# A change to a kernel

A Trainium2 kernel in raw Bass. Each change is traced through the code before it is run; then its result is given, and at the end why.

## The inputs

From the reference program:

~~~python
kernel_name = 'mk_lm_tower_d2_tok_ids256_r4_5f1791'
~~~

The reference program's inputs, by name, type and shape:

~~~text
x: int32 [128, 128]
fside_BS_outcomes: float32 [128, 128]
fside_BS_timestamps: float32 [128, 128]
L0_tok_h_q: float32 [25000, 64]
L0_tok_W_o: float32 [1]
L0_tok_W_dt: float32 [1]
L0_tok_W_proj_w: float32 [64, 66]
L0_tok_W_proj_b: float32 [64]
L0_tok_ln_g: float32 [64]
L0_tok_ln_b: float32 [64]
L0_attn_E: float32 [64, 256]
L0_attn_Dx: float32 [256, 64]
L0_attn_Dy: float32 [256, 64]
L0_ffn_gamma: float32 [64]
L0_ffn_beta: float32 [64]
L0_ffn_Wr: float32 [64, 8]
L0_ffn_br: float32 [8]
L0_ffn_W1: float32 [8, 64, 128]
L0_ffn_b1: float32 [8, 128]
L0_ffn_W2: float32 [8, 128, 64]
L0_ffn_b2: float32 [8, 64]
L1_attn_Wq: float32 [64, 64]
L1_attn_bq: float32 [64]
L1_attn_Wk: float32 [64, 64]
L1_attn_bk: float32 [64]
L1_attn_Wv: float32 [64, 64]
L1_attn_bv: float32 [64]
L1_attn_Wo: float32 [64, 64]
L1_attn_bo: float32 [64]
L1_ffn_Wg: float32 [64, 8]
L1_ffn_bg: float32 [8]
L1_ffn_W1: float32 [8, 64, 256]
L1_ffn_b1: float32 [8, 256]
L1_ffn_W2: float32 [8, 256, 64]
L1_ffn_b2: float32 [8, 64]
~~~

## The kernel

This version passes the check below. Parts that the changes do not touch are left out, as marked.

~~~python
from contextlib import ExitStack
import concourse.bass as bass
from concourse import mybir
ALU = mybir.AluOpType
ACT = mybir.ActivationFunctionType
AX = mybir.AxisListType
F32 = mybir.dt.float32
F32R = mybir.dt.float32r
I32 = mybir.dt.int32
U32 = mybir.dt.uint32
P = 128
G = 4
D = 64
N = 256
NCH = N // P
NE = 8
GT = G * P
EPS = 1e-5
DECAY = 0.97
TINY = 1e-12
LAYERS = 2
class Order:
    def __init__(self, eng, sem):
        self.eng, self.sem, self.n = eng, sem, 0
    def one(self):
        self.n += 1
        return 1
    def restart(self):
        if self.n:
            self.eng.wait_ge(self.sem, self.n)
            self.eng.sem_clear(self.sem)
            self.n = 0
class Weights:
    pass
def tower(nc, a, out):
    B = a["x"].shape[0]
    NG = B // G
    TOK = B * P
    NQ = a["L0_tok_h_q"].shape[0]
    H1 = a["L1_ffn_W1"].shape[2]
    ctx = ExitStack()
    with ctx:
        def sb(name, shape, dt=F32):
            return ctx.enter_context(nc.sbuf_tensor(name, shape, dt))
        def ps(name, shape):
            return ctx.enter_context(nc.psum_tensor(name, shape, F32))
        def sem(name):
            return ctx.enter_context(nc.semaphore(name))
        w = Weights()
        w.h_all = sb("h_all", [P, B, D])
        w.gates = [nc.dram_tensor(f"gates{layer}", (NE, TOK), F32).ap() for layer in range(2)]
# ... lines 52 to 68 left out
        w.f0_wr, w.f0_br = sb("f0_wr", [P, NE]), sb("f0_br", [P, NE])
        C1 = H1 // P
        w.f1_w1_hi, w.f1_w1_lo = sb("f1_w1_hi", [P, NE * H1], F32R), sb("f1_w1_lo", [P, NE * H1], F32R)
        w.f1_w2 = sb("f1_w2", [P, NE, C1, D])
        w.f1_b1 = sb("f1_b1", [P, NE, C1])
# ... lines 74 to 83 left out
        with ExitStack() as stage:
            _layer0(nc, a, w, NG, stage, None if LAYERS == 2 else out)
        if LAYERS == 2:
            nc.all_engine_barrier()
            with ExitStack() as stage:
                _layer1(nc, a, w, NG, stage, out)
def _setup(nc, a, w, B, NQ, stage):
    def sb(name, shape, dt=F32):
        return stage.enter_context(nc.sbuf_tensor(name, shape, dt))
    def sem(name):
        return stage.enter_context(nc.semaphore(name))
    bank = [stage.enter_context(nc.psum_tensor(f"st_bank{i}", [P, 512], F32)) for i in range(7)]
# ... lines 96 to 119 left out
    def row(ap, n):
        return ap.rearrange("(o d) -> o d", o=1).broadcast_to([n, ap.shape[0]])
    def col(ap):
        return ap.rearrange("(d o) -> d o", o=1)
# ... lines 124 to 165 left out
    ALL = 16 * len(loads)
    with nc.Block() as block:
        @block.sync
        def _(sp):
            with nc.allow_non_contiguous_dma(reason="small weights, once"):
                for dst, src in loads[0::2]:
                    sp.dma_start(dst, src).then_inc(loaded, 16)
# ... lines 173 to 220 left out
        def _(act):
            with nc.allow_non_contiguous_dma(reason="small weights, once"):
                for dst, src in loads[1::2]:
                    act.dma_start(dst, src).then_inc(loaded, 16)
            act.wait_ge(moved, 1)
            own = Order(act, a_order)
            nc.scalar.activation(logt[:], bank[6][:, 2 * P:3 * P], ACT.Abs).then_inc(a_order, own.one())
            act.wait_ge(a_order, own.n)
            nc.scalar.activation(w.feat_all[:, :, 1], logt[:], ACT.Ln, bias=1.0).then_inc(a_order, own.one())
            act.wait_ge(a_order, own.n)
            nc.scalar.activation(logt[:, 0:1], logt[:, 0:1], ACT.Copy).then_inc(made, 1)
# ... lines 232 to 278 left out
K = 8
def turns(eng, steps, NG, own, late=()):
    lanes = -(-steps // K)
    first = lanes - 1 + (lanes - 1) % 2
    def iteration(it, odd):
        for slot in range(K):
            for lane in sorted(range(lanes), key=lambda lane: (lane * K + slot in late, -lane)):
                g = it - lane
                if lane * K + slot < steps and not (isinstance(g, int) and not 0 <= g < NG):
                    yield lane * K + slot, g, (odd + lane) % 2
        own.restart()
    for it in range(first):
        yield from iteration(it, it % 2)
    with eng.Fori(first // 2, NG // 2) as pair:
        for u in range(2):
            yield from iteration(pair * 2 + u, u)
    for it in range(NG, NG + lanes - 1):
        yield from iteration(it, it % 2)
def some(count):
    return not (isinstance(count, int) and count <= 0)
def held(eng, value):
    return value if isinstance(value, int) else eng.snap(value)
def parity_count(g, q, each):
    return each * (g // 2 + 1) if isinstance(g, int) else g * (each // 2) + (each - q * (each // 2))
def wide(ap, n):
    return ap.unsqueeze(2).to_broadcast([ap.shape[0], ap.shape[1], n])
def rows(ap, n):
    return ap.unsqueeze(1).to_broadcast([ap.shape[0], n, ap.shape[1]])
(GATHER, _1, T1, PROJ, Z1, STATS2, E2, D2,
 T2, _9, U, _11, S, _13, R, _15,
 GRAM, _17, A, Z3, D3, T3, _22, Y,
 _24, V, H1, STATS5, V5, Z5, D5, T4,
 GATE, W, _34, WT, F0, F1, _38, F2,
 F2A, F3, F3A, F4, SUM, _45, TF) = range(47)
def _layer0(nc, a, w, NG, stage, out):
    def sb(name, shape, dt=F32):
        return stage.enter_context(nc.sbuf_tensor(name, shape, dt))
    def ps(name, shape):
        return stage.enter_context(nc.psum_tensor(name, shape, F32))
    def sem(name):
        return stage.enter_context(nc.semaphore(name))
    xin = [sb(f"xin{q}", [P, G, D + 4]) for q in range(2)]
    idx_g = sb("idx_g", [P, 2, G], I32)
    xt = sb("xt", [D + 3, GT])
    st = {k: sb(f"st{k}", [P, G, 2]) for k in range(1, 6)}
    bn = {k: sb(f"bn{k}", [P, G, 6]) for k in range(1, 6)}
    ve = {k: sb(f"ve{k}", [P, G]) for k in range(1, 6)}
    rs = {k: sb(f"rs{k}", [P, G]) for k in range(1, 6)}
    nb = {k: sb(f"nb{k}", [P, G]) for k in range(1, 6)}
    z = {k: sb(f"z{k}", [P, G, D]) for k in range(1, 6)}
    vn = {k: sb(f"vn{k}", [P, G]) for k in (2, 5)}
    rn = {k: sb(f"rn{k}", [P, G]) for k in (2, 5)}
    rr5 = sb("rr5", [P, G])
    zg = sb("zg", [P, G, D])
    h0 = sb("h0", [P, G, D])
    h1 = sb("h1", [P, G, D])
    lnv = [sb(f"lnv{q}", [P, G, D]) for q in range(2)]
    split = {k: sb(f"split{k}", [P, G, 2 * D], F32R) for k in (2, 3, 5)}
    et_in = sb("et_in", [P, GT], F32R)
    at_in = sb("at_in", [P, GT], F32R)
    xs = [sb(f"xs{q}", [P, GT], F32R) for q in range(2)]
    u = sb("u", [P, NCH, GT])
    m_c, r_c, s_c = (sb(n, [G, P]) for n in ("m_c", "r_c", "s_c"))
    sig = sb("sig", [G, P + 1])
    ab = sb("ab", [P, GT])
    d_in = sb("d_in", [P, NCH, GT])
    x = [sb(f"x{q}", [P, NCH, GT]) for q in range(2)]
    pm = sb("pm", [P, GT])
    y = sb("y", [P, NCH, GT])
    logits, top = sb("logits", [P, G, NE]), sb("top", [P, G, NE])
    ix, ixf = sb("ix", [P, G, NE], U32), sb("ixf", [P, G, 2])
    gap, th, wt2 = sb("gap", [P, G]), sb("th", [P, G]), sb("wt2", [P, G, 2])
    eq = sb("eq", [P, 2, G, NE])
    gate = sb("gate", [P, G, NE])
    gt = sb("gt", [G * NE, P])
    wb = [sb(f"wb{q}", [P, NE // 2, GT]) for q in range(2)]
    hid = sb("hid", [P, 2, 2, GT])
    part = sb("part", [P, 2, GT])
    acc = [sb(f"acc{q}", [P, GT]) for q in range(2)]
    p_t, p_tm, p_gr = ps("p_t", [P, 512]), ps("p_tm", [P, 2 * G, D]), ps("p_gr", [P, 512])
    p_u, p_h, p_y = ps("p_u", [P, NCH, GT]), ps("p_h", [P, 2, GT]), ps("p_y", [P, GT])
    gathered = [sem(f"gathered{q}") for q in range(2)]
    idx_ready, feat_ready = sem("idx_ready"), sem("feat_ready")
    t1_ready, xt_ready, proj_ready = sem("t1_ready"), sem("xt_ready"), sem("proj_ready")
    stats = {k: sem(f"stats{k}") for k in range(1, 6)}
    rstd = {k: sem(f"rstd{k}") for k in range(1, 6)}
    bias = {k: sem(f"bias{k}") for k in range(1, 6)}
    z_ready = {k: sem(f"z_ready{k}") for k in range(1, 6)}
    vn_ready = {k: sem(f"vn_ready{k}") for k in (2, 5)}
    rn_ready = {k: sem(f"rn_ready{k}") for k in (2, 5)}
    h0_ready, lnv_ready = sem("h0_ready"), sem("lnv_ready")
    split_ready = {k: sem(f"split_ready{k}") for k in (2, 3, 5)}
    t_ready = {k: sem(f"t_ready{k}") for k in (2, 3, 5)}
    in_ready = {k: sem(f"in_ready{k}") for k in (2, 3, 5)}
    u_psum, u_ready = sem("u_psum"), sem("u_ready")
    s_ready, r_ready, r_psum, ab_ready = sem("s_ready"), sem("r_ready"), sem("r_psum"), sem("ab_ready")
    x_ready, gram_ready, pm_ready, a_ready = sem("x_ready"), sem("gram_ready"), sem("pm_ready"), sem("a_ready")
    y_psum, y_ready, v_ready, h1_ready = sem("y_psum"), sem("y_ready"), sem("v_ready"), sem("h1_ready")
    logit_psum, gap_ready, th_ready = sem("logit_psum"), sem("gap_ready"), sem("th_ready")
    gate_ready, gt_psum, gt_stored = sem("gate_ready"), sem("gt_psum"), sem("gt_stored")
    wb_loaded = [sem(f"wb_loaded{q}") for q in range(2)]
    up_psum, hid_ready, down_psum = sem("up_psum"), sem("hid_ready"), sem("down_psum")
    part_ready, acc_ready, tf_ready, h2_ready = sem("part_ready"), sem("acc_ready"), sem("tf_ready"), sem("h2_ready")
    d_own, a_own, p_own, t_own, s_own = sem("d_own"), sem("a_own"), sem("p_own"), sem("t_own"), sem("s_own")
    ones_ready = sem("ones_ready")
    stored = sem("stored")
    NPAIR = NE // 2
    def ahead(g, n):
        return min(g + n, NG) if isinstance(g, int) else g + n
    def seqs(g):
        return w.h_all[:, bass.ds(g * G, G), :]
    with nc.Block() as block:
        @block.gpsimd
        def _(pool):
            own = Order(pool, p_own)
            for q in range(2):
                last = nc.gpsimd.memset(xin[q][:, :, D + 2:D + 4], 1.0)
            last.then_inc(ones_ready, 1)
            def power(k, src):
                nc.gpsimd.tensor_tensor(ve[k][:], src, w.eps[:], ALU.add).then_inc(p_own, own.one())
                pool.wait_ge(p_own, own.n)
            for step, g, q in turns(pool, TF + 1, NG, own):
                if step == GATHER:
                    if some(g - 1):
                        pool.wait_ge(t1_ready, g - 1)
                    nc.gpsimd.tensor_copy(idx_g[:, q, :], w.idx_all[:, bass.ds(g * G, G)]).then_inc(p_own, own.one())
                    nc.gpsimd.tensor_copy(xin[q][:, :, D:D + 2],
                                          w.feat_all[:, bass.ds(g * G, G), :]).then_inc(feat_ready, 1)
                    pool.wait_ge(p_own, own.n)
                    for j in range(G):
                        nc.gpsimd.indirect_dma_start(
                            out=xin[q][:, j, 0:D], out_offset=None, in_=a["L0_tok_h_q"],
                            in_offset=bass.IndirectOffsetOnAxis(ap=idx_g[:, q, j:j + 1], axis=0),
                        ).then_inc(gathered[q], 16)
                if step in (PROJ, STATS2, A, V, STATS5):
                    k = {PROJ: 1, STATS2: 2, A: 3, V: 4, STATS5: 5}[step]
                    pool.wait_ge(stats[k], g + 1)
                    power(k, st[k][:, :, 1])
                    nc.gpsimd.tensor_tensor(rs[k][:], ve[k][:], w.mhalf[:], ALU.pow).then_inc(rstd[k], 1)
                if step == Z1:
                    pool.wait_ge(z_ready[1], g + 1)
                    nc.gpsimd.tensor_tensor(zg[:], z[1][:], rows(w.lng[:], G), ALU.mult).then_inc(p_own, own.one())
                    pool.wait_ge(p_own, own.n)
                    nc.gpsimd.tensor_tensor(h0[:], zg[:], rows(w.lnb[:], G), ALU.add).then_inc(h0_ready, 1)
                if step in (E2, V5):
                    k = {E2: 2, V5: 5}[step]
                    pool.wait_ge(vn_ready[k], g + 1)
                    power(k, vn[k][:])
                    nc.gpsimd.tensor_tensor(rn[k][:], ve[k][:], w.mhalf[:], ALU.pow).then_inc(rn_ready[k], 1)
                if step == T2:
                    pool.wait_ge(z_ready[2], g + 1)
                    pool.wait_ge(rn_ready[2], g + 1)
                    nc.gpsimd.tensor_tensor(lnv[q][:], z[2][:], wide(rn[2][:], D), ALU.mult).then_inc(lnv_ready, 1)
                if step in (F2A, F3A, SUM):
                    p = {F2A: 1, F3A: 2, SUM: 3}[step]
                    pool.wait_ge(part_ready, g * NPAIR + (p + 1))
                    if p > 1:
                        pool.wait_ge(acc_ready, g * (NPAIR - 1) + (p - 1))
                    nc.gpsimd.tensor_tensor(acc[q][:], acc[q][:], part[:, p % 2, :], ALU.add).then_inc(acc_ready, 1)
        @block.tensor
        def _(pe):
            own = Order(pe, t_own)
            def transposes(src, width):
                for j in range(G):
                    last = nc.tensor.transpose(p_t[0:width, j * P:(j + 1) * P], src(j), w.ident[:])
                return last
            def stacked(dst, hi, lo, moving):
                nc.tensor.matmul(dst, hi, moving, start=True, stop=False)
                return nc.tensor.matmul(dst, lo, moving, start=False, stop=True)
            def down(g, p):
                pe.wait_ge(hid_ready, g * NE + (2 * p + 2))
                if some(g * NPAIR + p):
                    pe.wait_ge(part_ready, g * NPAIR + p)
                for half in range(2):
                    last = nc.tensor.matmul(p_y[half * D:half * D + D, :], w.f0_w2[:, 2 * p + half, 0, :],
                                            hid[:, p % 2, half, :], start=True, stop=True)
                last.then_inc(down_psum, 1)
            pe.wait_ge(ones_ready, 1)
            for step, g, q in turns(pe, TF + 1, NG, own, late=(WT, PROJ)):
                if step == T1:
                    pe.wait_ge(gathered[q], parity_count(g, q, 16 * G))
                    pe.wait_ge(feat_ready, g + 1)
                    transposes(lambda j: xin[q][:, j, 0:D + 3], D + 3).then_inc(t1_ready, 1)
                if step == PROJ:
                    pe.wait_ge(xt_ready, g + 1)
                    if some(g - 2):
                        pe.wait_ge(z_ready[4], g - 2)
                    for j in range(G):
                        last = nc.tensor.matmul(p_tm[:, j, :], xt[:, j * P:(j + 1) * P], w.wproj[:],
                                                start=True, stop=True)
                    last.then_inc(proj_ready, 1)
                if step in (T2, T3, T4):
                    k = {T2: 2, T3: 3, T4: 5}[step]
                    pe.wait_ge(split_ready[k], g + 1)
                    if step == T4:
                        pe.wait_ge(in_ready[3], ahead(g, 2))
                        if some(g - 1):
                            pe.wait_ge(h2_ready, g - 1)
                    transposes(lambda j: split[k][:, j, :].bitcast(F32), P).then_inc(t_ready[k], 1)
                if step == U:
                    pe.wait_ge(in_ready[2], g + 1)
                    for c in range(NCH):
                        cols = slice(c * P, (c + 1) * P)
                        last = stacked(p_u[:, c, :], w.dx_hi[:, cols], w.dx_lo[:, cols], et_in[:])
                    last.then_inc(u_psum, 1)
                if step == S:
                    pe.wait_ge(u_ready, g + 1)
                    for j in range(G):
                        for c in range(NCH):
                            last = nc.tensor.matmul(p_u[0:G, 0, 0:P], w.sel_in[:, j, :], u[:, c, j * P:(j + 1) * P],
                                                    start=(j + c == 0), stop=(j == G - 1 and c == NCH - 1))
                    last.then_inc(s_ready, 1)
                if step == R:
                    pe.wait_ge(r_ready, g + 1)
                    for j in range(G):
                        last = nc.tensor.matmul(p_gr[:, j * P:(j + 1) * P], w.sel_out[:, j, :], r_c[:],
                                                start=True, stop=True)
                    last.then_inc(r_psum, 1)
                if step == GRAM:
                    pe.wait_ge(x_ready, g + 1)
                    for j in range(G):
                        tile = slice(j * P, (j + 1) * P)
                        for c in range(NCH):
                            last = nc.tensor.matmul(p_gr[:, tile], x[q][:, c, tile], x[q][:, c, tile],
                                                    start=(c == 0), stop=(c == NCH - 1))
                    last.then_inc(gram_ready, 1)
                if step == A:
                    pe.wait_ge(pm_ready, g + 1)
                    pe.wait_ge(lnv_ready, g + 1)
                    for j in range(G):
                        last = nc.tensor.matmul(p_gr[:, j * D:(j + 1) * D], pm[:, j * P:(j + 1) * P], lnv[q][:, j, :],
                                                start=True, stop=True)
                    last.then_inc(a_ready, 1)
                if step == Y:
                    pe.wait_ge(in_ready[3], g + 1)
                    for c in range(NCH):
                        cols = slice(c * P, (c + 1) * P)
                        last = stacked(p_u[:, c, :], w.dy_hi[:, cols], w.dy_lo[:, cols], at_in[:])
                    last.then_inc(y_psum, 1)
                if step == V:
                    pe.wait_ge(y_ready, g + 1)
                    if some(g):
                        pe.wait_ge(gap_ready, g)
                    for j in range(G):
                        for c in range(NCH):
                            last = nc.tensor.matmul(p_tm[:, j, :], y[:, c, j * P:(j + 1) * P], w.et[:, c, :],
                                                    start=(c == 0), stop=(c == NCH - 1))
                    last.then_inc(v_ready, 1)
                if step == GATE:
                    pe.wait_ge(in_ready[5], g + 1)
                    for j in range(G):
                        last = nc.tensor.matmul(p_tm[:, 0, j * NE:(j + 1) * NE],
                                                xs[q][:, j * P:(j + 1) * P].bitcast(F32), w.f0_wr[:],
                                                start=True, stop=True)
                    last.then_inc(logit_psum, 1)
                if step == WT:
                    pe.wait_ge(gate_ready, g + 1)
                    pe.wait_ge(u_ready, ahead(g, 4))
                    nc.tensor.transpose(p_u[0:G * NE, 1, 0:P], gate[:].rearrange("p g e -> p (g e)"),
                                        w.ident[:]).then_inc(gt_psum, 1)
                if step in (F0, F1, F2, F3, F4):
                    p = (F0, F1, F2, F3, F4).index(step)
                    if p:
                        down(g, p - 1)
                    if p < NPAIR:
                        for half in range(2):
                            cols = slice((2 * p + half) * P, (2 * p + half + 1) * P)
                            last = stacked(p_h[:, half, :], w.f0_w1_hi[:, cols], w.f0_w1_lo[:, cols], xs[q][:])
                            last.then_inc(up_psum, 1)
                if step == TF:
                    pe.wait_ge(acc_ready, g * (NPAIR - 1) + (NPAIR - 1))
                    pe.wait_ge(in_ready[3], ahead(g, 4))
                    transposes(lambda j: acc[q][:, j * P:(j + 1) * P], P).then_inc(tf_ready, 1)
        @block.scalar
        def _(act):
            own = Order(act, a_own)
            def normalise(k, src, scale, offset):
                for j in range(G):
                    last = nc.scalar.activation(z[k][:, j, :], src(j), ACT.Identity, scale=scale[:, j:j + 1],
                                                bias=offset[:, j:j + 1])
                last.then_inc(z_ready[k], 1)
            nc.scalar.activation(th[:], w.eps[:], ACT.Gelu).then_inc(a_own, own.one())
            act.wait_ge(a_own, own.n)
            for step, g, q in turns(act, TF + 1, NG, own, late=(Z5, H1)):
                if step == T1:
                    act.wait_ge(t1_ready, g + 1)
                    nc.scalar.activation(xt[:], p_t[0:D + 3, :], ACT.Identity).then_inc(xt_ready, 1)
                if step == Z1:
                    act.wait_ge(bias[1], g + 1)
                    normalise(1, lambda j: p_tm[:, j, :], rs[1], nb[1])
                if step == E2:
                    act.wait_ge(bias[2], g + 1)
                    normalise(2, lambda j: h0[:, j, :], rs[2], nb[2])
                    nc.scalar.activation(seqs(g), h0[:], ACT.Identity).then_inc(a_own, own.one())
                if step == Z3:
                    act.wait_ge(bias[3], g + 1)
                    normalise(3, lambda j: p_gr[:, j * D:(j + 1) * D], rs[3], nb[3])
                if step == H1:
                    act.wait_ge(bias[4], g + 1)
                    normalise(4, lambda j: p_tm[:, j, :], rs[4], nb[4])
                if step == Z5:
                    act.wait_ge(bias[5], g + 1)
                    normalise(5, lambda j: h1[:, j, :], rr5, nb[5])
                if step in (T2, T3, T4):
                    k, dst = {T2: (2, et_in), T3: (3, at_in), T4: (5, xs[q])}[step]
                    act.wait_ge(t_ready[k], g + 1)
                    nc.scalar.activation(dst[:], p_t[:], ACT.Identity).then_inc(in_ready[k], 1)
                if step == U:
                    act.wait_ge(u_psum, g + 1)
                    nc.scalar.activation(u[:], p_u[:], ACT.Relu).then_inc(u_ready, 1)
                if step == R:
                    act.wait_ge(r_psum, g + 1)
                    nc.scalar.activation(ab[:], p_gr[:], ACT.Copy, scale=DECAY).then_inc(ab_ready, 1)
                if step == GATE:
                    act.wait_ge(gap_ready, g + 1)
                    nc.scalar.activation(th[:], gap[:], ACT.Tanh, scale=0.5).then_inc(th_ready, 1)
                if step == WT:
                    act.wait_ge(gt_psum, g + 1)
                    if some(g * 16):
                        act.wait_ge(gt_stored, g * 16)
                    nc.scalar.activation(gt[:], p_u[0:G * NE, 1, 0:P], ACT.Identity).then_inc(a_own, own.one())
                    if some((g - 1) * NPAIR):
                        act.wait_ge(part_ready, (g - 1) * NPAIR)
                    act.wait_ge(a_own, own.n)
                    act.dma_start(w.gates[0][:, bass.ds(g * GT, GT)].rearrange("e (j t) -> j e t", j=G),
                                  gt[:]).then_inc(gt_stored, 16)
                if step in (F0, F1, F2, F3):
                    p = (F0, F1, F2, F3, F4).index(step)
                    for half in range(2):
                        e = 2 * p + half
                        act.wait_ge(up_psum, g * NE + (e + 1))
                        nc.scalar.activation(hid[:, p % 2, half, :], p_h[:, half, :], ACT.Gelu,
                                             bias=w.f0_b1[:, e, 0:1]).then_inc(hid_ready, 1)
        @block.vector
        def _(dve):
            own = Order(dve, d_own)
            def moments(k, src):
                for j in range(G):
                    last = nc.vector.bn_stats(bn[k][:, j, :], src(j))
                last.then_inc(d_own, own.one())
                dve.wait_ge(d_own, own.n)
                for j in range(G):
                    last = nc.vector.bn_aggr(st[k][:, j, :], bn[k][:, j, :])
                last.then_inc(stats[k], 1)
            def offset(k, scale):
                nc.vector.scalar_tensor_tensor(nb[k][:], st[k][:, :, 0], -1.0, scale[:], ALU.mult,
                                               ALU.mult).then_inc(bias[k], 1)
            def normal_variance(k):
                nc.vector.tensor_tensor(vn[k][:], rs[k][:], rs[k][:], ALU.mult).then_inc(d_own, own.one())
                dve.wait_ge(d_own, own.n)
                nc.vector.tensor_tensor(vn[k][:], vn[k][:], st[k][:, :, 1], ALU.mult).then_inc(vn_ready[k], 1)
            def parts(k):
                nc.vector.tensor_copy(split[k][:, :, 0:D], z[k][:]).then_inc(d_own, own.one())
                dve.wait_ge(d_own, own.n)
                nc.vector.tensor_tensor(split[k][:, :, D:2 * D], z[k][:], split[k][:, :, 0:D].bitcast(F32),
                                        ALU.subtract).then_inc(split_ready[k], 1)
            nc.vector.memset(sig[:, 0:1], 0.0).then_inc(d_own, own.one())
            dve.wait_ge(d_own, own.n)
            for step, g, q in turns(dve, TF + 1, NG, own, late=(S, R, H1)):
                if step == PROJ:
                    dve.wait_ge(proj_ready, g + 1)
                    moments(1, lambda j: p_tm[:, j, :])
                if step == STATS2:
                    dve.wait_ge(h0_ready, g + 1)
                    moments(2, lambda j: h0[:, j, :])
                if step == A:
                    dve.wait_ge(a_ready, g + 1)
                    moments(3, lambda j: p_gr[:, j * D:(j + 1) * D])
                if step == V:
                    dve.wait_ge(v_ready, g + 1)
                    moments(4, lambda j: p_tm[:, j, :])
                if step == STATS5:
                    dve.wait_ge(h1_ready, g + 1)
                    moments(5, lambda j: h1[:, j, :])
                if step in (Z1, E2, Z3, H1):
                    k = {Z1: 1, E2: 2, Z3: 3, H1: 4}[step]
                    dve.wait_ge(rstd[k], g + 1)
                    offset(k, rs[k])
                if step == E2:
                    normal_variance(2)
                if step == V5:
                    dve.wait_ge(rstd[5], g + 1)
                    normal_variance(5)
                if step == Z5:
                    dve.wait_ge(rn_ready[5], g + 1)
                    nc.vector.tensor_tensor(rr5[:], rs[5][:], rn[5][:], ALU.mult).then_inc(d_own, own.one())
                    dve.wait_ge(d_own, own.n)
                    offset(5, rr5)
                if step in (D2, D3, D5):
                    k = {D2: 2, D3: 3, D5: 5}[step]
                    dve.wait_ge(z_ready[k], g + 1)
                    parts(k)
                if step == S:
                    dve.wait_ge(s_ready, g + 1)
                    nc.vector.tensor_copy(s_c[:], p_u[0:G, 0, 0:P]).then_inc(d_own, own.one())
                    dve.wait_ge(d_own, own.n)
                    nc.vector.tensor_tensor_scan(m_c[:], s_c[:], s_c[:], 0.0, ALU.max, ALU.max).then_inc(d_own, own.one())
                    for _ in range(4):
                        dve.wait_ge(d_own, own.n)
                        nc.vector.tensor_scalar(sig[:, 1:P + 1], m_c[:], DECAY / TINY, None, ALU.mult).then_inc(d_own, own.one())
                        dve.wait_ge(d_own, own.n)
                        nc.vector.scalar_tensor_tensor(m_c[:], sig[:, 0:P], DECAY, s_c[:], ALU.min, ALU.add).then_inc(d_own, own.one())
                    dve.wait_ge(d_own, own.n)
                    nc.vector.tensor_scalar(m_c[:], m_c[:], TINY, None, ALU.max).then_inc(d_own, own.one())
                    dve.wait_ge(d_own, own.n)
                    nc.vector.reciprocal(r_c[:], m_c[:]).then_inc(r_ready, 1)
                if step == R:
                    dve.wait_ge(ab_ready, g + 1)
                    nc.vector.tensor_tensor(d_in[:], u[:], rows(p_gr[:], NCH), ALU.mult).then_inc(d_own, own.one())
                    dve.wait_ge(d_own, own.n)
                    for c in range(NCH):
                        for j in range(G):
                            tile = slice(j * P, (j + 1) * P)
                            last = nc.vector.tensor_tensor_scan(x[q][:, c, tile], ab[:, tile], d_in[:, c, tile], 0.0,
                                                                ALU.mult, ALU.add)
                    last.then_inc(x_ready, 1)
                if step == GRAM:
                    dve.wait_ge(gram_ready, g + 1)
                    nc.vector.tensor_tensor(pm[:].rearrange("p (j t) -> p j t", j=G),
                                            p_gr[:].rearrange("p (j t) -> p j t", j=G),
                                            rows(w.decay[:], G), ALU.mult).then_inc(pm_ready, 1)
                if step == Y:
                    dve.wait_ge(y_psum, g + 1)
                    nc.vector.scalar_tensor_tensor(y[:], p_u[:], 0.0, x[q][:], ALU.max, ALU.mult).then_inc(y_ready, 1)
                if step == H1:
                    dve.wait_ge(z_ready[4], g + 1)
                    nc.vector.tensor_tensor(h1[:], seqs(g), z[4][:], ALU.add).then_inc(h1_ready, 1)
                    nc.vector.tensor_tensor(seqs(g), seqs(g), z[4][:], ALU.add).then_inc(d_own, own.one())
                if step == GATE:
                    dve.wait_ge(logit_psum, g + 1)
                    nc.vector.tensor_tensor(logits[:], p_tm[:, 0, 0:G * NE].rearrange("p (j e) -> p j e", j=G),
                                            rows(w.f0_br[:], G), ALU.add).then_inc(d_own, own.one())
                    dve.wait_ge(d_own, own.n)
                    for j in range(G):
                        last = nc.vector.max(top[:, j, :], logits[:, j, :])
                    last.then_inc(d_own, own.one())
                    dve.wait_ge(d_own, own.n)
                    nc.vector.tensor_tensor(gap[:], top[:, :, 0], top[:, :, 1], ALU.subtract).then_inc(gap_ready, 1)
                if step == W:
                    for j in range(G):
                        last = nc.vector.max_index(ix[:, j, :], top[:, j, :], logits[:, j, :])
                    last.then_inc(d_own, own.one())
                    dve.wait_ge(d_own, own.n)
                    nc.vector.tensor_copy(ixf[:], ix[:, :, 0:2]).then_inc(d_own, own.one())
                    dve.wait_ge(d_own, own.n)
                    for k in range(2):
                        nc.vector.tensor_tensor(eq[:, k, :, :], rows(w.iota_e[:], G), wide(ixf[:, :, k], NE),
                                                ALU.is_equal).then_inc(d_own, own.one())
                    dve.wait_ge(th_ready, g + 1)
                    nc.vector.tensor_scalar(wt2[:, :, 0], th[:], 0.5, 0.5, ALU.mult, ALU.add).then_inc(d_own, own.one())
                    nc.vector.tensor_scalar(wt2[:, :, 1], th[:], -0.5, 0.5, ALU.mult, ALU.add).then_inc(d_own, own.one())
                    dve.wait_ge(d_own, own.n)
                    for k in range(2):
                        nc.vector.tensor_tensor(eq[:, k, :, :], eq[:, k, :, :], wide(wt2[:, :, k], NE),
                                                ALU.mult).then_inc(d_own, own.one())
                    dve.wait_ge(d_own, own.n)
                    nc.vector.tensor_tensor(gate[:], eq[:, 0, :, :], eq[:, 1, :, :], ALU.add).then_inc(gate_ready, 1)
                if step in (F1, F2, F3, F4):
                    p = (F1, F2, F3, F4).index(step)
                    dve.wait_ge(down_psum, g * NPAIR + (p + 1))
                    if p == 0:
                        dve.wait_ge(wb_loaded[q], parity_count(g, q, 32))
                        if some(g - 1):
                            dve.wait_ge(tf_ready, g - 1)
                    elif p == 1:
                        if some(g * (NPAIR - 1)):
                            dve.wait_ge(acc_ready, g * (NPAIR - 1))
                    elif p == NPAIR - 1:
                        if some(g * (NPAIR - 1) + (p - 2)):
                            dve.wait_ge(acc_ready, g * (NPAIR - 1) + (p - 2))
                    dst = part[:, p % 2, :] if p else acc[q][:]
                    nc.vector.scalar_tensor_tensor(dst, p_y[:], w.f0_b2[:, p:p + 1], wb[q][:, p, :], ALU.add,
                                                   ALU.mult).then_inc(part_ready, 1)
                if step == TF:
                    dve.wait_ge(tf_ready, g + 1)
                    halves = p_t[:].rearrange("p (j two d) -> p two j d", j=G, two=2)
                    nc.vector.tensor_tensor(seqs(g), seqs(g), halves[:, 0], ALU.add).then_inc(d_own, own.one())
                    dve.wait_ge(d_own, own.n)
                    nc.vector.tensor_tensor(seqs(g), seqs(g), halves[:, 1], ALU.add).then_inc(h2_ready, 1)
        @block.sync
        def _(sp):
            own = Order(sp, s_own)
            for step, g, q in turns(sp, TF + 1, NG, own):
                if step == WT:
                    cols = bass.ds(held(sp, g * GT), GT)
                    sp.wait_ge(gt_stored, g * 16 + 16)
                    for half in range(2):
                        src = w.gates[0].rearrange("(p two) t -> two p t", two=2)[half][:, cols]
                        sp.dma_start(wb[q][half * D:half * D + D, :, :],
                                     src.unsqueeze(0).to_broadcast([D, NPAIR, GT])).then_inc(wb_loaded[q], 16)
            if out is not None:
                sp.wait_ge(h2_ready, NG)
                sp.dma_start(out.rearrange("b t d -> t b d"), w.h_all[:]).then_inc(stored, 16)
                sp.wait_ge(stored, 16)
(L_STATS, L_Z, L_D, L_T, L_QKV, L_SCORE, L_EXP, _L7,
 L_PT, L_OUT, M_STATS, M_Z, M_D, M_T, M_GATE, M_W,
 M_WT, _M17, _M18, _M19, M_F0, _M21, _M22, _M23,
 _M24, _M25, _M26, _M27, _M28, M_FLAST, M_SUM, _M31,
 _M32, _M33, M_TF) = range(35)
def _layer1(nc, a, w, NG, stage, out):
    def sb(name, shape, dt=F32):
        return stage.enter_context(nc.sbuf_tensor("l1_" + name, shape, dt))
    def ps(name, shape):
        return stage.enter_context(nc.psum_tensor("l1_" + name, shape, F32))
    def sem(name):
        return stage.enter_context(nc.semaphore("l1_" + name))
# ... lines 785 to 812 left out
    p_t, p_sc, p_gr = ps("p_t", [P, 512]), ps("p_sc", [P, 512]), ps("p_gr", [P, 512])
# ... lines 814 to 819 left out
    t_ready = {k: sem(f"t_ready{k}") for k in range(2)}
    in_ready = {k: sem(f"in_ready{k}") for k in range(2)}
    qk_psum, v_psum, q_ready, k_ready, v_ready = (sem(n) for n in ("qk_psum", "v_psum", "q_ready", "k_ready", "v_ready"))
    score_psum, top_ready, prob_ready, pt_psum, pt_ready = (
# ... lines 824 to 832 left out
    NPAIR = NE // 2
    CH = w.f1_w2.shape[2]
    NST = NPAIR * CH
    assert M_FLAST == M_F0 + NST + 1
    H1 = CH * P
    def seqs(g):
        return w.h_all[:, bass.ds(g * G, G), :]
    def ahead(g, n):
        return min(g + n, NG) if isinstance(g, int) else g + n
    with nc.Block() as block:
        @block.gpsimd
        def _(pool):
            own = Order(pool, p_own)
            for step, g, q in turns(pool, M_TF + 1, NG, own):
                if step in (L_STATS, M_STATS):
                    k = (L_STATS, M_STATS).index(step)
# ... lines 849 to 852 left out
                if step == L_T:
                    pool.wait_ge(z_ready[0], g + 1)
                    nc.gpsimd.tensor_tensor(seqs(g), seqs(g), rows(w.bo[:], G), ALU.add).then_inc(hb_ready, 1)
                if M_F0 < step <= M_SUM and (step - M_F0 - 2) % CH == 0:
                    p = (step - M_F0 - 2) // CH - 1
                    if p > 0:
                        pool.wait_ge(part_ready, g * NPAIR + (p + 1))
                        nc.gpsimd.tensor_tensor(acc[q][:], acc[q][:], part[:, p % 2, :], ALU.add).then_inc(acc_ready, 1)
                        if p < NPAIR - 1:
                            if some(g * (NPAIR - 1) + p):
                                pool.wait_ge(acc_ready, g * (NPAIR - 1) + p)
        @block.tensor
        def _(pe):
            own = Order(pe, t_own)
            def transposes(src):
                for j in range(G):
                    last = nc.tensor.transpose(p_t[:, j * P:(j + 1) * P], src(j), w.ident[:])
                return last
            def stacked(dst, hi, lo, moving):
                nc.tensor.matmul(dst, hi, moving, start=True, stop=False)
                return nc.tensor.matmul(dst, lo, moving, start=False, stop=True)
            for step, g, q in turns(pe, M_TF + 1, NG, own):
                if step in (L_T, M_T):
                    k = (L_T, M_T).index(step)
                    pe.wait_ge(split_ready[k], g + 1)
                    if k:
                        pe.wait_ge(in_ready[0], ahead(g, 2))
                    transposes(lambda j: split[k][:, j, :].bitcast(F32)).then_inc(t_ready[k], 1)
                if step == L_QKV:
                    pe.wait_ge(in_ready[0], g + 1)
                    stacked(p_sc[:], w.wqk_hi[:], w.wqk_lo[:], xa[:]).then_inc(qk_psum, 1)
                    for j in range(G):
# ... lines 885 to 904 left out
                if step == M_GATE:
                    pe.wait_ge(in_ready[1], g + 1)
                    pe.wait_ge(v_ready, ahead(g, 2))
                    for j in range(G):
# ... lines 909 to 916 left out
                if M_F0 <= step <= M_FLAST:
                    s = step - M_F0
                    if s >= 2:
                        p, c = divmod(s - 2, CH)
                        pe.wait_ge(hid_ready, g * NST + (s - 1))
                        if c == 0:
                            if some(g * NPAIR + p):
                                pe.wait_ge(part_ready, g * NPAIR + p)
                        for half in range(2):
# ... lines 926 to 929 left out
                    if s < NST:
                        p, c = divmod(s, CH)
                        for half in range(2):
                            at = (2 * p + half) * H1 + c * P
                            last = stacked(p_h[:, s % 2, half, :], w.f1_w1_hi[:, at:at + P], w.f1_w1_lo[:, at:at + P],
                                           xs[q][:])
# ... lines 936 to 941 left out
        def _(act):
            own = Order(act, a_own)
            for step, g, q in turns(act, M_TF + 1, NG, own):
                if step in (L_Z, M_Z):
                    k = (L_Z, M_Z).index(step)
# ... lines 947 to 957 left out
                if step in (L_T, M_T):
                    k, dst = ((0, xa), (1, xs[q]))[step == M_T]
                    act.wait_ge(t_ready[k], g + 1)
                    nc.scalar.activation(dst[:], p_t[:], ACT.Identity).then_inc(in_ready[k], 1)
                if step == L_QKV:
                    act.wait_ge(qk_psum, g + 1)
# ... lines 964 to 977 left out
                if step == M_WT:
                    act.wait_ge(gt_psum, g + 1)
                    if some(g * 16):
                        act.wait_ge(gt_stored, g * 16)
                    nc.scalar.activation(gt[:], p_gr[0:G * NE, 0:P], ACT.Identity).then_inc(a_own, own.one())
                    if some((g - 1) * NPAIR):
                        act.wait_ge(part_ready, (g - 1) * NPAIR)
                    act.wait_ge(a_own, own.n)
# ... lines 986 to 997 left out
        def _(dve):
            own = Order(dve, d_own)
            for step, g, q in turns(dve, M_TF + 1, NG, own):
                if step in (L_STATS, M_STATS):
                    k = (L_STATS, M_STATS).index(step)
# ... lines 1003 to 1063 left out
                if step == M_W:
# ... lines 1065 to 1081 left out
                    nc.vector.tensor_tensor(gate[:], eq[:, 0, :, :], eq[:, 1, :, :], ALU.add).then_inc(gate_ready, 1)
                if M_F0 + CH < step <= M_FLAST and (step - M_F0 - 1) % CH == 0:
                    p = (step - M_F0 - 1) // CH - 1
                    dve.wait_ge(down_psum, g * NPAIR + (p + 1))
                    if p == 0:
                        dve.wait_ge(wb_loaded[q], parity_count(g, q, 32))
                        if some(g - 1):
                            dve.wait_ge(tf_ready, g - 1)
                    elif p == 1:
                        if some(g * (NPAIR - 1)):
                            dve.wait_ge(acc_ready, g * (NPAIR - 1))
                    elif p == NPAIR - 1:
                        if some(g * (NPAIR - 1) + (p - 2)):
                            dve.wait_ge(acc_ready, g * (NPAIR - 1) + (p - 2))
                    dst = part[:, p % 2, :] if p else acc[q][:]
# ... lines 1097 to 1105 left out
        def _(sp):
            own = Order(sp, s_own)
            for step, g, q in turns(sp, M_TF + 1, NG, own):
                if step == M_WT:
                    cols = bass.ds(held(sp, g * GT), GT)
# ... lines 1111 to 1115 left out
                if step == M_TF:
                    sp.wait_ge(h4_ready, g + 1)
                    sp.dma_start(out[bass.ds(g * G, G), :, :].rearrange("b t d -> t b d"), seqs(g)).then_inc(stored, 16)
            sp.wait_ge(stored, 16 * NG)
def kernel(**inputs):
    import numpy as _np
# ... lines 1122 to 1126 left out
    for name, value in inputs.items():
        value = _np.ascontiguousarray(value)
        arrays[f"in_{name}"] = value
        aps[name] = nc.dram_tensor(f"in_{name}", value.shape, _mybir.dt.from_np(value.dtype), kind="ExternalInput").ap()
    shape = (*inputs["x"].shape, inputs["L0_tok_h_q"].shape[1])
    out = nc.dram_tensor("out", shape, _mybir.dt.float32, kind="ExternalOutput").ap()
# ... lines 1133 to 1135 left out
~~~

## The check

Each version is built for the chip and then run in the instruction-level simulator with its race detector on. The run must end, and the outputs must be finite and agree with the reference within bounds. A version can fail by a data race, a semaphore race, a deadlock, NaN or inf, wrong values, a read of memory that it has not written, or a refusal by the build. The simulator fills memory that was never written with NaN and refuses most reads of bytes that still belong to an earlier tile.

## Change 1, to the kernel above

~~~diff
--- before.py
+++ after.py
@@ -454,7 +454,7 @@
                                             hid[:, p % 2, half, :], start=True, stop=True)
                 last.then_inc(down_psum, 1)
             pe.wait_ge(ones_ready, 1)
-            for step, g, q in turns(pe, TF + 1, NG, own, late=(WT, PROJ)):
+            for step, g, q in turns(pe, TF + 1, NG, own, late=(WT, PROJ, GATE)):
                 if step == T1:
                     pe.wait_ge(gathered[q], parity_count(g, q, 16 * G))
                     pe.wait_ge(feat_ready, g + 1)
@@ -470,6 +470,8 @@
                 if step in (T2, T3, T4):
                     k = {T2: 2, T3: 3, T4: 5}[step]
                     pe.wait_ge(split_ready[k], g + 1)
+                    if step == T2 and some(g - 2):
+                        pe.wait_ge(in_ready[5], g - 2)
                     if step == T4:
                         pe.wait_ge(in_ready[3], ahead(g, 2))
                         if some(g - 1):
@@ -559,7 +561,7 @@
                 last.then_inc(z_ready[k], 1)
             nc.scalar.activation(th[:], w.eps[:], ACT.Gelu).then_inc(a_own, own.one())
             act.wait_ge(a_own, own.n)
-            for step, g, q in turns(act, TF + 1, NG, own, late=(Z5, H1)):
+            for step, g, q in turns(act, TF + 1, NG, own, late=(Z5, H1, GATE)):
                 if step == T1:
                     act.wait_ge(t1_ready, g + 1)
                     nc.scalar.activation(xt[:], p_t[0:D + 3, :], ACT.Identity).then_inc(xt_ready, 1)
@@ -634,7 +636,7 @@
                                         ALU.subtract).then_inc(split_ready[k], 1)
             nc.vector.memset(sig[:, 0:1], 0.0).then_inc(d_own, own.one())
             dve.wait_ge(d_own, own.n)
-            for step, g, q in turns(dve, TF + 1, NG, own, late=(S, R, H1)):
+            for step, g, q in turns(dve, TF + 1, NG, own, late=(S, R, H1, GATE)):
                 if step == PROJ:
                     dve.wait_ge(proj_ready, g + 1)
                     moments(1, lambda j: p_tm[:, j, :])
~~~

### Trace

1. Hunks in order.
   - PE `turns`: `GATE` joins `late`. It writes `p_tm[:, 0, 0:32]`, reads `xs[q]`, and increments `logit_psum`.
   - PE `T2`: new wait `in_ready[5] >= g - 2` before the transposes into `p_t`.
   - ACT `turns`: `GATE` late. It reads `gap`, writes `th`, and increments `th_ready`.
   - DVE `turns`: `GATE` late. It reads `p_tm`, writes `logits`, `top` and `gap`, and increments `gap_ready`.

2. Slots. `GATE` is 32, so slot 0, lane 4. The others in slot 0 are GATHER (0), T2 (8), GRAM (16), 24 (empty) and F2A (40). `lanes` is 6. In iteration it, PE ran GATE(it-4), GRAM(it-2), T2(it-1); now it runs GRAM, T2, GATE. ACT now runs T2, GATE. DVE now runs GRAM, GATE. No step crosses a slot.

3. Does T2 overwrite `p_t` before ACT has copied T4? T4 is 31, slot 7, lane 3, so iteration it-1 transposes group it-4. The old cover was `pe.wait_ge(in_ready[5], g + 1)` in GATE(it-4), value it-3. The new wait in T2 with g = it-1 has value g-2 = it-3, the same.
   - it=3: T2 g=2, `some(0)` false; T4 group 0 comes later, in slot 7.
   - it=4: g=3 waits for 1, which is T4 group 0 of iteration 3.
   - it=6, first in the loop: g=5 waits for 3, group 2 of iteration 5.
   - it=NG: g=NG-1 waits for NG-3, group NG-4 of iteration NG-1.

   Every value is exact, and `in_ready[5]` is never cleared in the loop.

4. Other readers of `p_t` before T2. TF(it-6) of iteration it-1 is read by DVE; T4(it-4) waits `h2_ready >= g - 1` = it-5, which covers group it-6. T1 is closed by PROJ's `xt_ready` wait. T3 is closed by Y in slot 7, `pe.wait_ge(in_ready[3], g + 1)`, also in iterations 2 and 3 where T4 is not yet there. After T2, U waits `in_ready[2]` before T1, since in slot 2 lane 1 precedes lane 0.

5. Did GRAM lean on GATE's wait? It writes `p_gr`, whose last contents are R(it-2), read by ACT into `ab` and by DVE into `d_in`. `pe.wait_ge(x_ready, g + 1)` follows both reads, because DVE waits `ab_ready` first.

6. `p_tm` before GATE writes it. Group it-1's projection is read by DVE moments and by ACT Z1 in slot 4 of iteration it-1. GATE still waits for `in_ready[5]` of T4 in slot 7, after Z1 on ACT, whose queue the Trainium skill's PSUM page calls strict FIFO; Z1 itself waited on `bias[1]`, after the moments. V(it-4)'s readers precede DVE's add in H1, which T4 of that group depends on.

7. `p_tm` after GATE. V(it-3) in slot 1 waits `gap_ready >= g` = it-3, covering GATE(it-4), which is still issued in slot 0. PROJ comes later, in slot 3. First trip it=4: GATE 0, then V g=1 waits for 1. In the tail at it=NG+3, GATE NG-1 has no V behind it.

8. Is `gap` or `th` overwritten early? DVE W(g) in slot 1 waits `th_ready >= g+1` before the next GATE rewrites `gap`. ACT GATE(g+1) waits `gap_ready >= g+2`, which DVE raises only after W(g), whose final `own` waits cover the reads of `th`. `logits` and `top` have only DVE readers, with waits inside W before the gate is formed and `own.restart()` at iteration end.

9. `d_own` counts. GRAM on DVE adds no `d_own` increment, so GATE still starts from zero after the restart and each `own.n` is unchanged. The PE and ACT GATE steps use no own counter.

10. Could the new order close a cycle? PE T2 waits for `split_ready[2]` from D2 in DVE slot 7 of iteration it-1 and for ACT T4 of slot 7, both before any slot 0 work. ACT T2 waits for PE T2. PE GATE follows without needing ACT T2. DVE GRAM needs only PE GRAM. Then DVE GATE, ACT GATE and DVE W run in that order. All arrows point forward.

11. `et_in`: ACT T2 writes it after `t_ready[2]`, which PE raises behind U(it-2), and matmuls complete in program order. `xs[q]` is rewritten by T4 of group g+2, two iterations on, so the shift inside slot 0 does not reach it. Layer 1's printed code is untouched.

12. Weighing. No operand or allocation changes; the added register value g-2 has the form PROJ already uses. The riskiest access is T2's write of `p_t` over T4's data, closed by `pe.wait_ge(in_ready[5], g - 2)` with exactly the former value. No fault is found, so the forecast is a pass.

Verdict before the run: it passes the check (chance of passing: 95 in 100).

### Result

The version passed the check.

## Why change 1 passed

A near version failed with a data race:

~~~text
PsumBankConflict: PSUM bank conflict (core 0): PE WRITE(p_t) and the earlier Activation READ(p_t) both use PSUM bank 0, partitions 0-31, and nothing orders them: the earlier instruction is Activation instruction #97 and engine PE is only synchronized with Activation instructions through #95.
Prior Instruction I-1975 : ACT Activation wait:S[t_ready5]>=1 out=[dt.float32r@xs0_set:[[512, 128], [1, 512]]] in=[dt.float32@p_t_set:[[512, 128], [1, 512]], 0, 1, 0] func=ActivationFunctionType.Identity  update:S[in_ready5]++1
[cut]
~~~

From that version to this one:

~~~diff
--- before.py
+++ after.py
@@ -471,4 +471,6 @@
                     k = {T2: 2, T3: 3, T4: 5}[step]
                     pe.wait_ge(split_ready[k], g + 1)
+                    if step == T2 and some(g - 2):
+                        pe.wait_ge(in_ready[5], g - 2)
                     if step == T4:
                         pe.wait_ge(in_ready[3], ahead(g, 2))
~~~

`p_t` is one PSUM tensor shared by T1, T2, T3, T4 and TF. T4 of group it-4 fills it in slot 7 of iteration it-1, and ACT copies it into `xs[q]`, raising `in_ready[5]`. The next PE writer is T2 of group it-1, in slot 0 of iteration it. In the kernel before the change, GATE of group it-4 stood in front of T2 and waited `pe.wait_ge(in_ready[5], g + 1)`, value it-3. With GATE in `late`, T2 is issued before that wait.

The added `pe.wait_ge(in_ready[5], g - 2)` gives g-2 = it-3, the same value, so ACT's read is finished before the transposes write.

The near version has the late GATE without this wait. Its message names PE WRITE(`p_t`) against the earlier Activation READ(`p_t`) that writes `xs0` and increments `in_ready5`, which is T4's copy. The PE instruction is not named; by issue order it is likely T2. PE was ordered with ACT only through #95, while the read is #97. The deciding rule is in the message: two engines on one PSUM bank and the same partitions need an order. The PSUM skill page also calls for a semaphore guard by bank and quadrant. GATE's other effects hold: V still waits on `gap_ready`, and GATE on `in_ready[5]`. Behaviour on a chip was not run.

The trace in hindsight. The forecast was right. Step 3 decided it: the removed cover and the new wait both come to it-3, checked at it = 3, 4, 6 and NG.

Step 4 is false in "also in iterations 2 and 3 where T4 is not yet there". T4 is in lane 3, so group 0's T4 is issued in iteration 3, as step 3 itself says; of those two only iteration 2 lacks it. The closing line, Y's `in_ready[3]` wait, holds in both.

The pass agrees with steps 5 to 8 and 10 on `p_gr`, `p_tm`, `gap`, `th` and the absence of a cycle. No step rested on left-out lines.

To carry over. When a step is moved later in an engine's issue order, list the waits it carried for steps that followed it. For each shared PSUM tensor, check that the next writer still waits, with the same count, for the other engine's last read.
